# A change to a kernel

A Trainium2 kernel in Tile for eight cores. Each change is traced through the code before it is run; then its result is given, and at the end why.

## The inputs

From the reference program:

~~~python
kernel_name = 'mk_xattn_seq_d1_seqx_r4_e59146'
~~~

The reference program's inputs, by name, type and shape, before any split over the cores:

~~~text
x: bfloat16 [8, 512, 256]
ctx_1024: bfloat16 [8, 1601, 256]
L0_xattn_Wq: bfloat16 [256, 256]
L0_xattn_bq: bfloat16 [256]
L0_xattn_Wk: bfloat16 [256, 256]
L0_xattn_bk: bfloat16 [256]
L0_xattn_Wv: bfloat16 [256, 256]
L0_xattn_bv: bfloat16 [256]
L0_xattn_Wo: bfloat16 [256, 256]
L0_xattn_bo: bfloat16 [256]
L0_xattn_ln_g: bfloat16 [256]
L0_xattn_ln_b: bfloat16 [256]
~~~

## The kernel

This version passes the check below.

~~~python
from concourse import mybir
from concourse.libnrt import PhysicalAddress, logical_to_physical_core_id
from concourse.masks import make_identity
from concourse.kernels.custom_comms.operand import get_peer_info
BF = mybir.dt.bfloat16
F32 = mybir.dt.float32
ALU = mybir.AluOpType
ACTF = mybir.ActivationFunctionType
ET = mybir.EngineType
N = 512
D = 256
S = 1601
KT = 13
TAIL = S - 12 * 128
SPLITS = [(0, 2), (2, 2)]
def input_shard_spec():
    b = ("core_a", "core_b", "hbm")
    return {"x": (b, None, None), "ctx_1024": (b, None, None)}
def kernel(tc, ins, outs):
    nc = tc.nc
    out = outs[0]
    x, ctx = ins["x"], ins["ctx_1024"]
    W = {k: ins["L0_xattn_" + k] for k in ("Wq", "bq", "Wk", "bk", "Wv", "bv", "Wo", "bo", "ln_g", "ln_b")}
    with (
        tc.sbuf_pool(name="const", bufs=1) as cp,
        tc.sbuf_pool(name="ptile", bufs=8) as pp,
        tc.sbuf_pool(name="work", bufs=3) as wp,
        tc.psum_pool(name="ps", bufs=3) as sps,
        tc.psum_pool(name="pa", bufs=2) as aps,
    ):
        every = cp.tile([128, 8, 4, D], BF, name="every")
        with tc.collective(replica_groups=[list(range(8))], shared_outs=[every[:]], sems=len(SPLITS)) as cc:
            body(tc, nc, cc, out, x, ctx, W, every, cp, pp, wp, sps, aps)
def body(tc, nc, cc, out, x, ctx, W, every, cp, pp, wp, sps, aps):
    x_sb = cp.tile([128, 4, D], BF, name="x_sb")
    nc.sync.dma_start(out=x_sb[:], in_=x[0].rearrange("(p t) d -> p t d", t=4))
    c_sb = cp.tile([128, KT, D], BF, name="c_sb")
    wq_sb = cp.tile([128, 2, D], BF, name="wq_sb")
    wk_sb = cp.tile([128, 2, D], BF, name="wk_sb")
    wv_sb = cp.tile([128, 2, D], BF, name="wv_sb")
    nc.scalar.dma_start(out=wq_sb[:], in_=W["Wq"][:, :].rearrange("(k p) n -> p k n", p=128))
    cmain = ctx[0][0:1536, :].rearrange("(p t) d -> p t d", t=12)
    nc.sync.dma_start(out=c_sb[:, 0:4], in_=cmain[:, 0:4])
    nc.scalar.dma_start(out=wk_sb[:], in_=W["Wk"][:, :].rearrange("(k p) n -> p k n", p=128))
    nc.sync.dma_start(out=c_sb[:, 4:12], in_=cmain[:, 4:12])
    nc.sync.dma_start(out=c_sb[0:TAIL, 12], in_=ctx[0][1536:S, :])
    nc.scalar.dma_start(out=wv_sb[:], in_=W["Wv"][:, :].rearrange("(k p) n -> p k n", p=128))
    bq_p = cp.tile([128, 4], BF, name="bq_p")
    bk_p = cp.tile([128, 4], BF, name="bk_p")
    wo_p = cp.tile([128, 4, D], BF, name="wo_p")
    nc.gpsimd.memset(bq_p[:], 0.0)
    nc.gpsimd.memset(bk_p[:], 1.0)
    ident = cp.tile([128, 128], BF, name="ident")
    make_identity(nc, ident[:])
    wqp = cp.tile([128, 2, 16, 32], BF, name="wqp")
    wkp = cp.tile([128, 2, 16, 32], BF, name="wkp")
    nc.vector.memset(wqp[:], 0.0)
    nc.vector.memset(wkp[:], 0.0)
    nc.gpsimd.memset(wo_p[:], 0.0)
    v_p = cp.tile([128, KT, 16, 32], BF, name="v_p")
    nc.gpsimd.memset(v_p[:], 1.0)
    for b, t in (("bq", bq_p), ("bk", bk_p)):
        src = W[b][:].rearrange("(g j d) -> j d g", j=4, d=16)
        for j in range(4):
            nc.gpsimd.dma_start(out=t[32 * j:32 * j + 16, :], in_=src[j])
    bv_b = cp.tile([128, D], BF, name="bv_b")
    g_b = cp.tile([128, D], BF, name="g_b")
    b_b = cp.tile([128, D], BF, name="b_b")
    nc.scalar.dma_start(out=bv_b[:], in_=W["bv"][:].partition_broadcast(128))
    wsrc = W["Wo"][:, :].rearrange("(g j d) n -> j d g n", j=4, d=16)
    for j in range(4):
        nc.gpsimd.dma_start(out=wo_p[32 * j:32 * j + 16], in_=wsrc[j])
    nc.gpsimd.dma_start(out=wo_p[16:17, 0, :], in_=W["bo"][:].unsqueeze(0))
    nc.gpsimd.dma_start(out=g_b[:], in_=W["ln_g"][:].partition_broadcast(128))
    nc.gpsimd.dma_start(out=b_b[:], in_=W["ln_b"][:].partition_broadcast(128))
    for (dst, srcw) in ((wqp, wq_sb), (wkp, wk_sb)):
        nc.vector.tensor_copy(dst[:, :, :, 0:16], srcw[:].rearrange("p k (h d) -> p k h d", d=16))
    xT = cp.tile([128, 2, 4, 128], BF, name="xT")
    ps = sps.tile([128, 2, 4, 128], BF, name="s", tag="s")
    for k in range(2):
        for t in range(4):
            nc.tensor.transpose(ps[:, k, t, :], x_sb[:, t, 128 * k:128 * k + 128], ident[:])
    nc.vector.tensor_copy(xT[:], ps[:])
    QT = cp.tile([128, 4, 512], BF, name="QT")
    KTt = cp.tile([128, 4, KT * 128], BF, name="KTt")
    cT = cp.tile([128, 2, KT, 128], BF, name="cT")
    def q_proj(g0):
        ps = sps.tile([128, 2, 512], F32, name="s", tag="s")
        for i in range(2):
            for k in range(2):
                nc.tensor.matmul(ps[:, i], lhsT=wqp[:, k, 4 * (g0 + i):4 * (g0 + i) + 4, :], rhs=xT[:, k], start=(k == 0), stop=(k == 1))
        for i in range(2):
            nc.vector.tensor_scalar(QT[:, g0 + i], ps[:, i], bq_p[:, g0 + i:g0 + i + 1], 0.25, op0=ALU.add, op1=ALU.mult)
    def c_transpose(t0, nt):
        ps = sps.tile([128, 2, nt, 128], BF, name="s", tag="s")
        for k in range(2):
            for t in range(nt):
                rows = TAIL if t0 + t == 12 else 128
                nc.tensor.transpose(ps[:, k, t, 0:rows], c_sb[0:rows, t0 + t, 128 * k:128 * k + 128], ident[0:rows, 0:rows])
        if t0 == 12:
            nc.vector.tensor_copy(cT[:, :, 12, 0:TAIL], ps[:, :, 0, 0:TAIL])
        else:
            nc.vector.tensor_copy(cT[:, :, t0:t0 + nt], ps[:])
    def k_proj(g, t0, nt, eng):
        cols = (nt - 1) * 128 + (TAIL if t0 + nt == KT else 128)
        ps = sps.tile([128, 1024], F32, name="s", tag="s")
        for c0 in range(0, cols, 512):
            w = min(512, cols - c0)
            for k in range(2):
                nc.tensor.matmul(ps[:, c0:c0 + w], lhsT=wkp[:, k, 4 * g:4 * g + 4, :],
                                 rhs=cT[:, k].rearrange("p t c -> p (t c)")[:, t0 * 128 + c0:t0 * 128 + c0 + w], start=(k == 0), stop=(k == 1))
        dst = KTt[:, g, t0 * 128:t0 * 128 + cols]
        if eng == "act":
            nc.scalar.activation(dst, ps[:, 0:cols], ACTF.Identity, bias=bkf[:, g:g + 1])
        else:
            nc.vector.tensor_scalar(dst, ps[:, 0:cols], bk_p[:, g:g + 1], None, op0=ALU.add)
    def v_proj(t0, nt):
        ps = sps.tile([128, nt, D], F32, name="s", tag="s")
        for t in range(nt):
            rows = TAIL if t0 + t == 12 else 128
            for k in range(2):
                nc.tensor.matmul(ps[0:rows, t], lhsT=cT[:, k, t0 + t, 0:rows], rhs=wv_sb[:, k], start=(k == 0), stop=(k == 1))
        for t in range(nt):
            rows = TAIL if t0 + t == 12 else 128
            nc.vector.tensor_tensor(v_p[0:rows, t0 + t, :, 0:16], ps[0:rows, t].rearrange("p (h d) -> p h d", d=16),
                                    bv_b[0:rows].rearrange("p (h d) -> p h d", d=16), op=ALU.add)
    bkf = cp.tile([128, 4], F32, name="bkf")
    nc.vector.tensor_copy(bkf[:], bk_p[:])
    q_proj(0)
    c_transpose(0, 4)
    k_proj(0, 0, 4, "dve")
    c_transpose(4, 4)
    c_transpose(8, 4)
    c_transpose(12, 1)
    k_proj(0, 4, 8, "dve")
    k_proj(0, 12, 1, "dve")
    for t in range(0, 12, 4):
        v_proj(t, 4)
    v_proj(12, 1)
    q_proj(2)
    def k_rest(g):
        k_proj(g, 0, 8, "dve")
        k_proj(g, 8, 5, "dve")
    attnT = cp.tile([128, 4, 512], BF, name="attnT")
    kps = [(0, 2), (2, 2), (4, 2), (6, 2), (8, 2), (10, 2), (12, 1)]
    def score(g, q0, w, kt0, nk, hp):
        rows = TAIL if kt0 == 12 else 128
        ps = sps.tile([128, 2, nk, w], F32, name="s", tag="s", padded_shape=None) if False else sps.tile([128, 2, 512], F32, name="s", tag="s")
        p = pp.tile([128, 2, nk, w], BF, name=f"p{nk}", tag="p")
        for i in range(nk):
            for hh in range(2):
                j = 2 * hp + hh
                k0 = (kt0 + i) * 128
                nc.tensor.matmul(ps[0:rows, hh, i * w:(i + 1) * w], lhsT=KTt[32 * j:32 * j + 32, g, k0:k0 + rows],
                                 rhs=QT[32 * j:32 * j + 32, g, q0:q0 + w], start=True, stop=True, tile_position=(32 * j, 0))
        nc.scalar.activation(p[0:rows].rearrange("p h k w -> p h (k w)"), ps[0:rows, :, 0:nk * w], ACTF.Exp)
        return p
    def av(g, acc, w, kt0, nk, ptiles):
        rows = TAIL if kt0 == 12 else 128
        for i in range(nk):
            for j in range(4):
                nc.tensor.matmul(acc[32 * j:32 * j + 32, 0:w], lhsT=v_p[0:rows, kt0 + i, 4 * g + j, :],
                                 rhs=ptiles[j // 2][0:rows, j % 2, i], start=(kt0 + i == 0), stop=(kt0 + i == 12), tile_position=(0, 32 * j))
    def finish(g, acc, q0, w):
        den = wp.tile([128, 512], F32, name="den", tag="den")
        nc.vector.stream_shuffle(den[:, 0:w], acc[:, 0:w], [16] * 32)
        rec = wp.tile([128, 512], F32, name="rec", tag="rec")
        nc.vector.reciprocal(rec[:, 0:w], den[:, 0:w])
        nc.vector.tensor_tensor(attnT[:, g, q0:q0 + w], acc[:, 0:w], rec[:, 0:w], op=ALU.mult)
    y = cp.tile([128, 4, D], BF, name="y")
    eps_t = cp.tile([128, 4], F32, name="eps_t")
    mhalf = cp.tile([128, 4], F32, name="mhalf")
    nc.gpsimd.memset(mhalf[:], -0.5)
    def epilogue(s, t0, nt):
        o = sps.tile([128, 4, D], F32, name="s", tag="s")
        r = wp.tile([128, 4, D], F32, name="r", tag="r")
        st = wp.tile([128, 4, 6], F32, name="st", tag="st")
        mv = wp.tile([128, 4, 2], F32, name="mv", tag="mv")
        rs = wp.tile([128, 4], F32, name="rs", tag="rs")
        for t in range(nt):
            for g in range(4):
                nc.tensor.matmul(o[:, t], lhsT=attnT[:, g, (t0 + t) * 128:(t0 + t + 1) * 128], rhs=wo_p[:, g], start=(g == 0), stop=(g == 3))
            nc.vector.tensor_tensor(r[:, t], o[:, t], x_sb[:, t0 + t], op=ALU.add)
            nc.vector.bn_stats(st[:, t], r[:, t])
            nc.vector.bn_aggr(mv[:, t], st[:, t])
        ve = wp.tile([128, 4], F32, name="ve", tag="ve")
        nc.vector.tensor_scalar(ve[:, 0:nt], mv[:, 0:nt, 1], 1e-5, None, op0=ALU.add)
        nc.gpsimd.tensor_tensor(rs[:, 0:nt], ve[:, 0:nt], mhalf[:, 0:nt], op=ALU.pow)
        for t in range(nt):
            u = wp.tile([128, D], F32, name="u", tag="u")
            nc.vector.scalar_tensor_tensor(u[:], r[:, t], mv[:, t, 0:1], g_b[:], op0=ALU.subtract, op1=ALU.mult)
            nc.vector.scalar_tensor_tensor(y[:, t0 + t], u[:], rs[:, t:t + 1], b_b[:], op0=ALU.mult, op1=ALU.add)
        ship(s, t0, nt)
    orow = out[:, :, :].rearrange("b (p t) d -> b p t d", t=4)
    def ship(s, t0, nt):
        tl = slice(t0, t0 + nt)
        for arm in tc.SwitchCoreId([ET.Pool, ET.SP], n=128):
            rank = arm.logical % 8
            base = arm.logical - rank
            if rank:
                peer = get_peer_info(arm.pa, _pa(arm, base))
                cc.remote_dma(every[:, rank, tl], y[:, tl], remote_sem=cc.sems[s], pid=peer.peer_pid,
                              routing_id=peer.peer_routing_id, dma_engine_mask=peer.peer_dma_mask)
            else:
                if s == 0:
                    cc.wait_entry_barrier(synchronizes=[every[:]])
                inc = 0
                for r in range(1, 8):
                    inc += get_peer_info(_pa(arm, base + r), arm.pa).peer_dma_mask.bit_count()
                cc.wait_inc(cc.sems[s], inc, acquire=[every[:]])
                nc.sync.dma_start(out=orow[0, :, tl], in_=y[:, tl])
                for r in range(1, 8):
                    nc.sync.dma_start(out=orow[r, :, tl], in_=every[:, r, tl])
    for s, (t0, nt) in enumerate(SPLITS):
        q0, w = t0 * 128, nt * 128
        units = [(g, kt0, nk) for g in range(4) for (kt0, nk) in kps]
        pend = None
        accs = {}
        for (g, kt0, nk) in units:
            if s == 0 and kt0 == 4 and g < 3:
                k_rest(g + 1)
            pt = [score(g, q0, w, kt0, nk, hp) for hp in range(2)]
            if pend is not None:
                do_av(av, finish, aps, accs, pend, q0, w)
            pend = (g, kt0, nk, pt)
        do_av(av, finish, aps, accs, pend, q0, w)
        epilogue(s, t0, nt)
def do_av(av, finish, aps, accs, pend, q0, w):
    g, kt0, nk, pt = pend
    if kt0 == 0:
        accs[g] = aps.tile([128, 512], F32, name="acc", tag="acc")
    av(g, accs[g], w, kt0, nk, pt)
    if kt0 == 12:
        finish(g, accs[g], q0, w)
def _pa(arm, logical):
    return PhysicalAddress.from_phys(logical_to_physical_core_id(logical, arm.node_id_4), node_id=arm.node_id_4)
~~~

## The check

Each version is built for the chip and then run in the instruction-level simulator with its race detector on. The run must end, and the outputs must be finite and agree with the reference within bounds. A version can fail by a data race, a semaphore race, a deadlock, NaN or inf, wrong values, a read of memory that it has not written, or a refusal by the build. The simulator fills memory that was never written with NaN and refuses most reads of bytes that still belong to an earlier tile. Tile gives a tile its slot at its first write; tiles of one tag take their slots in the order in which the code first writes them, while other ready work may be reordered; a deadlock over slots is found when the kernel is built.

## Change 1, to the kernel above

~~~diff
--- before.py
+++ after.py
@@ -4,6 +4,7 @@
 from concourse.kernels.custom_comms.operand import get_peer_info
 BF = mybir.dt.bfloat16
 F32 = mybir.dt.float32
+U32 = mybir.dt.uint32
 ALU = mybir.AluOpType
 ACTF = mybir.ActivationFunctionType
 ET = mybir.EngineType
@@ -12,7 +13,7 @@
 S = 1601
 KT = 13
 TAIL = S - 12 * 128
-SPLITS = [(0, 2), (2, 2)]
+SPLITS = [(0, 2), (2, 1), (3, 1)]
 def input_shard_spec():
     b = ("core_a", "core_b", "hbm")
     return {"x": (b, None, None), "ctx_1024": (b, None, None)}
@@ -23,129 +24,166 @@
     W = {k: ins["L0_xattn_" + k] for k in ("Wq", "bq", "Wk", "bk", "Wv", "bv", "Wo", "bo", "ln_g", "ln_b")}
     with (
         tc.sbuf_pool(name="const", bufs=1) as cp,
-        tc.sbuf_pool(name="ptile", bufs=8) as pp,
+        tc.sbuf_pool(name="ptile", bufs=16) as pp,
         tc.sbuf_pool(name="work", bufs=3) as wp,
         tc.psum_pool(name="ps", bufs=3) as sps,
-        tc.psum_pool(name="pa", bufs=2) as aps,
+        tc.psum_pool(name="pa", bufs=1) as aps,
+        tc.psum_pool(name="pm", bufs=1) as mps,
     ):
         every = cp.tile([128, 8, 4, D], BF, name="every")
         with tc.collective(replica_groups=[list(range(8))], shared_outs=[every[:]], sems=len(SPLITS)) as cc:
-            body(tc, nc, cc, out, x, ctx, W, every, cp, pp, wp, sps, aps)
-def body(tc, nc, cc, out, x, ctx, W, every, cp, pp, wp, sps, aps):
+            body(tc, nc, cc, out, x, ctx, W, every, cp, pp, wp, sps, aps, mps)
+def body(tc, nc, cc, out, x, ctx, W, every, cp, pp, wp, sps, aps, mps):
     x_sb = cp.tile([128, 4, D], BF, name="x_sb")
-    nc.sync.dma_start(out=x_sb[:], in_=x[0].rearrange("(p t) d -> p t d", t=4))
     c_sb = cp.tile([128, KT, D], BF, name="c_sb")
     wq_sb = cp.tile([128, 2, D], BF, name="wq_sb")
     wk_sb = cp.tile([128, 2, D], BF, name="wk_sb")
     wv_sb = cp.tile([128, 2, D], BF, name="wv_sb")
+    brow = cp.tile([1, 2, 16, 32], BF, name="brow")
+    bv_b = cp.tile([128, D], BF, name="bv_b")
+    g_b = cp.tile([128, D], BF, name="g_b")
+    b_b = cp.tile([128, D], BF, name="b_b")
+    wo_p = cp.tile([128, 4, D], BF, name="wo_p")
+    xs = x[0].rearrange("(p t) d -> p t d", t=4)
+    cmain = ctx[0][0:1536, :].rearrange("(p t) d -> p t d", t=12)
+    nc.sync.dma_start(out=x_sb[:, 0:2], in_=xs[:, 0:2])
     nc.scalar.dma_start(out=wq_sb[:], in_=W["Wq"][:, :].rearrange("(k p) n -> p k n", p=128))
-    cmain = ctx[0][0:1536, :].rearrange("(p t) d -> p t d", t=12)
-    nc.sync.dma_start(out=c_sb[:, 0:4], in_=cmain[:, 0:4])
+    nc.sync.dma_start(out=c_sb[:, 0:2], in_=cmain[:, 0:2])
     nc.scalar.dma_start(out=wk_sb[:], in_=W["Wk"][:, :].rearrange("(k p) n -> p k n", p=128))
-    nc.sync.dma_start(out=c_sb[:, 4:12], in_=cmain[:, 4:12])
+    nc.sync.dma_start(out=c_sb[:, 2:6], in_=cmain[:, 2:6])
+    nc.sync.dma_start(out=c_sb[:, 6:12], in_=cmain[:, 6:12])
     nc.sync.dma_start(out=c_sb[0:TAIL, 12], in_=ctx[0][1536:S, :])
-    nc.scalar.dma_start(out=wv_sb[:], in_=W["Wv"][:, :].rearrange("(k p) n -> p k n", p=128))
-    bq_p = cp.tile([128, 4], BF, name="bq_p")
-    bk_p = cp.tile([128, 4], BF, name="bk_p")
-    wo_p = cp.tile([128, 4, D], BF, name="wo_p")
-    nc.gpsimd.memset(bq_p[:], 0.0)
-    nc.gpsimd.memset(bk_p[:], 1.0)
+    nc.vector.memset(brow[:, 0], 0.0)
+    nc.vector.memset(brow[:, 1], 1.0)
+    nc.gpsimd.dma_start(out=brow[:, 0, :, 0:16], in_=W["bq"][:].rearrange("(o h d) -> o h d", o=1, d=16))
+    nc.gpsimd.dma_start(out=brow[:, 1, :, 0:16], in_=W["bk"][:].rearrange("(o h d) -> o h d", o=1, d=16))
+    nc.sync.dma_start(out=wv_sb[:], in_=W["Wv"][:, :].rearrange("(k p) n -> p k n", p=128))
+    nc.sync.dma_start(out=bv_b[:], in_=W["bv"][:].partition_broadcast(128))
+    nc.sync.dma_start(out=x_sb[:, 2:4], in_=xs[:, 2:4])
     ident = cp.tile([128, 128], BF, name="ident")
     make_identity(nc, ident[:])
     wqp = cp.tile([128, 2, 16, 32], BF, name="wqp")
     wkp = cp.tile([128, 2, 16, 32], BF, name="wkp")
-    nc.vector.memset(wqp[:], 0.0)
-    nc.vector.memset(wkp[:], 0.0)
+    warm = cp.tile([128, 8], F32, name="warm")
+    nc.vector.memset(warm[:], 0.0)
+    nc.scalar.activation(warm[:], warm[:], ACTF.Exp)
+    nc.vector.memset(wqp[:].rearrange("p k h d -> p (k h d)").bitcast(U32), 0)
+    nc.vector.memset(wkp[:].rearrange("p k h d -> p (k h d)").bitcast(U32), 0)
+    v_p = cp.tile([128, KT, 16, 32], BF, name="v_p")
+    for t in range(0, 12, 4):
+        nc.gpsimd.memset(v_p[:, t:t + 4, :, 16:32], 1.0)
+    nc.gpsimd.memset(v_p[:, 12, :, 16:32], 1.0)
     nc.gpsimd.memset(wo_p[:], 0.0)
-    v_p = cp.tile([128, KT, 16, 32], BF, name="v_p")
-    nc.gpsimd.memset(v_p[:], 1.0)
-    for b, t in (("bq", bq_p), ("bk", bk_p)):
-        src = W[b][:].rearrange("(g j d) -> j d g", j=4, d=16)
-        for j in range(4):
-            nc.gpsimd.dma_start(out=t[32 * j:32 * j + 16, :], in_=src[j])
-    bv_b = cp.tile([128, D], BF, name="bv_b")
-    g_b = cp.tile([128, D], BF, name="g_b")
-    b_b = cp.tile([128, D], BF, name="b_b")
-    nc.scalar.dma_start(out=bv_b[:], in_=W["bv"][:].partition_broadcast(128))
+    mhalf = cp.tile([128, 4], F32, name="mhalf")
+    nc.gpsimd.memset(mhalf[:], -0.5)
     wsrc = W["Wo"][:, :].rearrange("(g j d) n -> j d g n", j=4, d=16)
     for j in range(4):
-        nc.gpsimd.dma_start(out=wo_p[32 * j:32 * j + 16], in_=wsrc[j])
-    nc.gpsimd.dma_start(out=wo_p[16:17, 0, :], in_=W["bo"][:].unsqueeze(0))
-    nc.gpsimd.dma_start(out=g_b[:], in_=W["ln_g"][:].partition_broadcast(128))
-    nc.gpsimd.dma_start(out=b_b[:], in_=W["ln_b"][:].partition_broadcast(128))
-    for (dst, srcw) in ((wqp, wq_sb), (wkp, wk_sb)):
-        nc.vector.tensor_copy(dst[:, :, :, 0:16], srcw[:].rearrange("p k (h d) -> p k h d", d=16))
+        nc.sync.dma_start(out=wo_p[32 * j:32 * j + 16], in_=wsrc[j])
+    nc.sync.dma_start(out=wo_p[16:17, 0, :], in_=W["bo"][:].unsqueeze(0))
+    nc.sync.dma_start(out=g_b[:], in_=W["ln_g"][:].partition_broadcast(128))
+    nc.sync.dma_start(out=b_b[:], in_=W["ln_b"][:].partition_broadcast(128))
+    def wpad(dst, src, h0, h1):
+        nc.vector.tensor_copy(dst[:, :, h0:h1, 0:16], src[:].rearrange("p k (h d) -> p k h d", d=16)[:, :, h0:h1])
     xT = cp.tile([128, 2, 4, 128], BF, name="xT")
-    ps = sps.tile([128, 2, 4, 128], BF, name="s", tag="s")
-    for k in range(2):
-        for t in range(4):
-            nc.tensor.transpose(ps[:, k, t, :], x_sb[:, t, 128 * k:128 * k + 128], ident[:])
-    nc.vector.tensor_copy(xT[:], ps[:])
     QT = cp.tile([128, 4, 512], BF, name="QT")
     KTt = cp.tile([128, 4, KT * 128], BF, name="KTt")
     cT = cp.tile([128, 2, KT, 128], BF, name="cT")
-    def q_proj(g0):
-        ps = sps.tile([128, 2, 512], F32, name="s", tag="s")
+    bias_f = cp.tile([128, 2, 4], F32, name="bias_f")
+    def bank(shape, dt=F32, early=False):
+        if early:
+            return sps.tile(shape, dt, name="s", tag="s", padded_shape=None)
+        return mps.tile(shape, dt, name="m", tag="m")
+    def bias_cols():
+        ps = bank([128, 2, 4])
         for i in range(2):
-            for k in range(2):
-                nc.tensor.matmul(ps[:, i], lhsT=wqp[:, k, 4 * (g0 + i):4 * (g0 + i) + 4, :], rhs=xT[:, k], start=(k == 0), stop=(k == 1))
-        for i in range(2):
-            nc.vector.tensor_scalar(QT[:, g0 + i], ps[:, i], bq_p[:, g0 + i:g0 + i + 1], 0.25, op0=ALU.add, op1=ALU.mult)
-    def c_transpose(t0, nt):
-        ps = sps.tile([128, 2, nt, 128], BF, name="s", tag="s")
+            for g in range(4):
+                nc.tensor.matmul(ps[:, i, g:g + 1], lhsT=brow[0:1, i, 4 * g:4 * g + 4, :], rhs=ident[0:1, 0:1], start=True, stop=True)
+        nc.vector.tensor_copy(bias_f[:], ps[:])
+    def x_transpose(t0, nt, early=False):
+        ps = bank([128, 2, nt, 128], BF, early)
+        for k in range(2):
+            for t in range(nt):
+                nc.tensor.transpose(ps[:, k, t, :], x_sb[:, t0 + t, 128 * k:128 * k + 128], ident[:])
+        nc.vector.tensor_copy(xT[:, :, t0:t0 + nt], ps[:])
+    def q_proj(g, t0, nt, early=False):
+        ps = bank([128, nt * 128], F32, early)
+        for k in range(2):
+            nc.tensor.matmul(ps[:], lhsT=wqp[:, k, 4 * g:4 * g + 4, :], rhs=xT[:, k, t0:t0 + nt], start=(k == 0), stop=(k == 1))
+        nc.vector.tensor_scalar(QT[:, g, t0 * 128:(t0 + nt) * 128], ps[:], bias_f[:, 0, g:g + 1], 0.25, op0=ALU.add, op1=ALU.mult)
+    def c_transpose(t0, nt, early=False, eng="dve"):
+        ps = bank([128, 2, nt, 128], BF, early)
         for k in range(2):
             for t in range(nt):
                 rows = TAIL if t0 + t == 12 else 128
                 nc.tensor.transpose(ps[:, k, t, 0:rows], c_sb[0:rows, t0 + t, 128 * k:128 * k + 128], ident[0:rows, 0:rows])
-        if t0 == 12:
-            nc.vector.tensor_copy(cT[:, :, 12, 0:TAIL], ps[:, :, 0, 0:TAIL])
+        w = TAIL if t0 == 12 else 128
+        if eng == "act":
+            nc.scalar.copy(cT[:, :, t0:t0 + nt, 0:w], ps[:, :, :, 0:w])
         else:
-            nc.vector.tensor_copy(cT[:, :, t0:t0 + nt], ps[:])
-    def k_proj(g, t0, nt, eng):
+            nc.vector.tensor_copy(cT[:, :, t0:t0 + nt, 0:w], ps[:, :, :, 0:w])
+    def k_proj(g, t0, nt, early=False, eng="dve"):
         cols = (nt - 1) * 128 + (TAIL if t0 + nt == KT else 128)
-        ps = sps.tile([128, 1024], F32, name="s", tag="s")
-        for c0 in range(0, cols, 512):
-            w = min(512, cols - c0)
-            for k in range(2):
-                nc.tensor.matmul(ps[:, c0:c0 + w], lhsT=wkp[:, k, 4 * g:4 * g + 4, :],
-                                 rhs=cT[:, k].rearrange("p t c -> p (t c)")[:, t0 * 128 + c0:t0 * 128 + c0 + w], start=(k == 0), stop=(k == 1))
+        ps = bank([128, cols], F32, early)
+        for k in range(2):
+            nc.tensor.matmul(ps[:], lhsT=wkp[:, k, 4 * g:4 * g + 4, :],
+                             rhs=cT[:, k].rearrange("p t c -> p (t c)")[:, t0 * 128:t0 * 128 + cols], start=(k == 0), stop=(k == 1))
         dst = KTt[:, g, t0 * 128:t0 * 128 + cols]
         if eng == "act":
-            nc.scalar.activation(dst, ps[:, 0:cols], ACTF.Identity, bias=bkf[:, g:g + 1])
+            nc.scalar.activation(dst, ps[:], ACTF.Identity, bias=bias_f[:, 1, g:g + 1])
         else:
-            nc.vector.tensor_scalar(dst, ps[:, 0:cols], bk_p[:, g:g + 1], None, op0=ALU.add)
+            nc.vector.tensor_scalar(dst, ps[:], bias_f[:, 1, g:g + 1], None, op0=ALU.add)
     def v_proj(t0, nt):
-        ps = sps.tile([128, nt, D], F32, name="s", tag="s")
-        for t in range(nt):
-            rows = TAIL if t0 + t == 12 else 128
+        ps = bank([128, nt, D])
+        rows = TAIL if t0 == 12 else 128
+        for t in range(nt):
             for k in range(2):
                 nc.tensor.matmul(ps[0:rows, t], lhsT=cT[:, k, t0 + t, 0:rows], rhs=wv_sb[:, k], start=(k == 0), stop=(k == 1))
         for t in range(nt):
-            rows = TAIL if t0 + t == 12 else 128
             nc.vector.tensor_tensor(v_p[0:rows, t0 + t, :, 0:16], ps[0:rows, t].rearrange("p (h d) -> p h d", d=16),
                                     bv_b[0:rows].rearrange("p (h d) -> p h d", d=16), op=ALU.add)
-    bkf = cp.tile([128, 4], F32, name="bkf")
-    nc.vector.tensor_copy(bkf[:], bk_p[:])
-    q_proj(0)
-    c_transpose(0, 4)
-    k_proj(0, 0, 4, "dve")
-    c_transpose(4, 4)
-    c_transpose(8, 4)
-    c_transpose(12, 1)
-    k_proj(0, 4, 8, "dve")
-    k_proj(0, 12, 1, "dve")
-    for t in range(0, 12, 4):
-        v_proj(t, 4)
-    v_proj(12, 1)
-    q_proj(2)
-    def k_rest(g):
-        k_proj(g, 0, 8, "dve")
-        k_proj(g, 8, 5, "dve")
+    wpad(wqp, wq_sb, 0, 4)
+    bias_cols()
+    x_transpose(0, 2, early=True)
+    c_transpose(0, 2, early=True, eng="act")
+    wpad(wkp, wk_sb, 0, 4)
+    q_proj(0, 0, 2, early=True)
+    k_proj(0, 0, 2, early=True, eng="act")
+    c_transpose(2, 2, early=True, eng="act")
+    k_proj(0, 2, 2, early=True)
+    def rest_pads():
+        wpad(wqp, wq_sb, 4, 16)
+        wpad(wkp, wk_sb, 4, 16)
+    tasks = []
+    done = {("q", 0), ("k", 0, 0), ("k", 0, 1), ("k", 0, 2), ("k", 0, 3)}
+    def add(f, *a):
+        tasks.append((f, a))
+    def run_task():
+        f, a = tasks.pop(0)
+        f(*a)
+        if f is q_proj and a[1] == 0:
+            done.add(("q", a[0]))
+        if f is k_proj:
+            for i in range(a[2]):
+                done.add(("k", a[0], a[1] + i))
+    add(c_transpose, 4, 4); add(k_proj, 0, 4, 4)
+    add(v_proj, 0, 2); add(v_proj, 2, 2)
+    add(c_transpose, 8, 4); add(k_proj, 0, 8, 4)
+    add(v_proj, 4, 2); add(v_proj, 6, 2)
+    add(c_transpose, 12, 1); add(k_proj, 0, 12, 1)
+    add(v_proj, 8, 2); add(v_proj, 10, 2)
+    add(v_proj, 12, 1); add(rest_pads)
+    add(x_transpose, 2, 2); add(q_proj, 1, 0, 4)
+    for g in (1, 2, 3):
+        if g > 1:
+            add(q_proj, g, 0, 4)
+        for t in range(0, 12, 4):
+            add(k_proj, g, t, 4)
+        add(k_proj, g, 12, 1)
+    add(q_proj, 0, 2, 2)
     attnT = cp.tile([128, 4, 512], BF, name="attnT")
-    kps = [(0, 2), (2, 2), (4, 2), (6, 2), (8, 2), (10, 2), (12, 1)]
     def score(g, q0, w, kt0, nk, hp):
         rows = TAIL if kt0 == 12 else 128
-        ps = sps.tile([128, 2, nk, w], F32, name="s", tag="s", padded_shape=None) if False else sps.tile([128, 2, 512], F32, name="s", tag="s")
+        ps = sps.tile([128, 2, 512], F32, name="s", tag="s")
         p = pp.tile([128, 2, nk, w], BF, name=f"p{nk}", tag="p")
         for i in range(nk):
             for hh in range(2):
@@ -155,43 +193,44 @@
                                  rhs=QT[32 * j:32 * j + 32, g, q0:q0 + w], start=True, stop=True, tile_position=(32 * j, 0))
         nc.scalar.activation(p[0:rows].rearrange("p h k w -> p h (k w)"), ps[0:rows, :, 0:nk * w], ACTF.Exp)
         return p
+    acc_t = aps.tile([128, 2, 256], F32, name="acc")
+    nacc = [0]
     def av(g, acc, w, kt0, nk, ptiles):
         rows = TAIL if kt0 == 12 else 128
         for i in range(nk):
             for j in range(4):
-                nc.tensor.matmul(acc[32 * j:32 * j + 32, 0:w], lhsT=v_p[0:rows, kt0 + i, 4 * g + j, :],
+                nc.tensor.matmul(acc[32 * j:32 * j + 32], lhsT=v_p[0:rows, kt0 + i, 4 * g + j, :],
                                  rhs=ptiles[j // 2][0:rows, j % 2, i], start=(kt0 + i == 0), stop=(kt0 + i == 12), tile_position=(0, 32 * j))
     def finish(g, acc, q0, w):
-        den = wp.tile([128, 512], F32, name="den", tag="den")
-        nc.vector.stream_shuffle(den[:, 0:w], acc[:, 0:w], [16] * 32)
-        rec = wp.tile([128, 512], F32, name="rec", tag="rec")
+        den = wp.tile([128, 256], F32, name="den", tag="den")
+        nc.vector.stream_shuffle(den[:, 0:w], acc, [16] * 32)
+        rec = wp.tile([128, 256], F32, name="rec", tag="rec")
         nc.vector.reciprocal(rec[:, 0:w], den[:, 0:w])
-        nc.vector.tensor_tensor(attnT[:, g, q0:q0 + w], acc[:, 0:w], rec[:, 0:w], op=ALU.mult)
-    y = cp.tile([128, 4, D], BF, name="y")
-    eps_t = cp.tile([128, 4], F32, name="eps_t")
-    mhalf = cp.tile([128, 4], F32, name="mhalf")
-    nc.gpsimd.memset(mhalf[:], -0.5)
+        nc.vector.tensor_tensor(attnT[:, g, q0:q0 + w], acc, rec[:, 0:w], op=ALU.mult)
     def epilogue(s, t0, nt):
-        o = sps.tile([128, 4, D], F32, name="s", tag="s")
-        r = wp.tile([128, 4, D], F32, name="r", tag="r")
-        st = wp.tile([128, 4, 6], F32, name="st", tag="st")
-        mv = wp.tile([128, 4, 2], F32, name="mv", tag="mv")
-        rs = wp.tile([128, 4], F32, name="rs", tag="rs")
-        for t in range(nt):
+        o = mps.tile([128, 2, D], F32, name="m", tag="m")
+        st = wp.tile([128, 2, 6], F32, name="st", tag="st")
+        mv = wp.tile([128, 2, 2], F32, name="mv", tag="mv")
+        rs = wp.tile([128, 2], F32, name="rs", tag="rs")
+        ve = wp.tile([128, 2], F32, name="ve", tag="ve")
+        for t in range(nt):
+            nc.tensor.matmul(o[:, t], lhsT=ident[:], rhs=x_sb[:, t0 + t], start=True, stop=False)
             for g in range(4):
-                nc.tensor.matmul(o[:, t], lhsT=attnT[:, g, (t0 + t) * 128:(t0 + t + 1) * 128], rhs=wo_p[:, g], start=(g == 0), stop=(g == 3))
-            nc.vector.tensor_tensor(r[:, t], o[:, t], x_sb[:, t0 + t], op=ALU.add)
-            nc.vector.bn_stats(st[:, t], r[:, t])
+                nc.tensor.matmul(o[:, t], lhsT=attnT[:, g, (t0 + t) * 128:(t0 + t + 1) * 128], rhs=wo_p[:, g], start=False, stop=(g == 3))
+        for t in range(nt):
+            nc.vector.bn_stats(st[:, t], o[:, t])
             nc.vector.bn_aggr(mv[:, t], st[:, t])
-        ve = wp.tile([128, 4], F32, name="ve", tag="ve")
         nc.vector.tensor_scalar(ve[:, 0:nt], mv[:, 0:nt, 1], 1e-5, None, op0=ALU.add)
         nc.gpsimd.tensor_tensor(rs[:, 0:nt], ve[:, 0:nt], mhalf[:, 0:nt], op=ALU.pow)
+        us = []
         for t in range(nt):
             u = wp.tile([128, D], F32, name="u", tag="u")
-            nc.vector.scalar_tensor_tensor(u[:], r[:, t], mv[:, t, 0:1], g_b[:], op0=ALU.subtract, op1=ALU.mult)
-            nc.vector.scalar_tensor_tensor(y[:, t0 + t], u[:], rs[:, t:t + 1], b_b[:], op0=ALU.mult, op1=ALU.add)
+            nc.vector.scalar_tensor_tensor(u[:], o[:, t], mv[:, t, 0:1], g_b[:], op0=ALU.subtract, op1=ALU.mult)
+            us.append(u)
+        for t in range(nt):
+            nc.vector.scalar_tensor_tensor(every[:, 0, t0 + t], us[t][:], rs[:, t:t + 1], b_b[:], op0=ALU.mult, op1=ALU.add)
         ship(s, t0, nt)
-    orow = out[:, :, :].rearrange("b (p t) d -> b p t d", t=4)
+    orow = out[:, :, :].rearrange("b (p t) d -> p b t d", t=4)
     def ship(s, t0, nt):
         tl = slice(t0, t0 + nt)
         for arm in tc.SwitchCoreId([ET.Pool, ET.SP], n=128):
@@ -199,7 +238,7 @@
             base = arm.logical - rank
             if rank:
                 peer = get_peer_info(arm.pa, _pa(arm, base))
-                cc.remote_dma(every[:, rank, tl], y[:, tl], remote_sem=cc.sems[s], pid=peer.peer_pid,
+                cc.remote_dma(every[:, rank, tl], every[:, 0, tl], remote_sem=cc.sems[s], pid=peer.peer_pid,
                               routing_id=peer.peer_routing_id, dma_engine_mask=peer.peer_dma_mask)
             else:
                 if s == 0:
@@ -208,29 +247,39 @@
                 for r in range(1, 8):
                     inc += get_peer_info(_pa(arm, base + r), arm.pa).peer_dma_mask.bit_count()
                 cc.wait_inc(cc.sems[s], inc, acquire=[every[:]])
-                nc.sync.dma_start(out=orow[0, :, tl], in_=y[:, tl])
-                for r in range(1, 8):
-                    nc.sync.dma_start(out=orow[r, :, tl], in_=every[:, r, tl])
+                for t in range(t0, t0 + nt):
+                    nc.sync.dma_start(out=orow[:, :, t], in_=every[:, :, t])
+    LAG = 2
     for s, (t0, nt) in enumerate(SPLITS):
         q0, w = t0 * 128, nt * 128
+        step = 512 // w
+        kps = [(k, step) for k in range(0, 12, step)] + [(12, 1)]
         units = [(g, kt0, nk) for g in range(4) for (kt0, nk) in kps]
-        pend = None
+        pend = []
         accs = {}
+        def pop():
+            g, kt0, nk, pt = pend.pop(0)
+            if kt0 == 0:
+                accs[g] = acc_t[:, nacc[0] % 2, 0:w]
+                nacc[0] += 1
+            av(g, accs[g], w, kt0, nk, pt)
+            if kt0 == 12:
+                finish(g, accs[g], q0, w)
         for (g, kt0, nk) in units:
-            if s == 0 and kt0 == 4 and g < 3:
-                k_rest(g + 1)
+            while ("q", g) not in done or ("k", g, kt0 + nk - 1) not in done:
+                run_task()
             pt = [score(g, q0, w, kt0, nk, hp) for hp in range(2)]
-            if pend is not None:
-                do_av(av, finish, aps, accs, pend, q0, w)
-            pend = (g, kt0, nk, pt)
-        do_av(av, finish, aps, accs, pend, q0, w)
+            pend.append((g, kt0, nk, pt))
+            if s == 0:
+                for _ in range(2 if g == 0 else 1):
+                    if tasks:
+                        run_task()
+            if len(pend) > LAG:
+                pop()
+        while tasks:
+            run_task()
+        while pend:
+            pop()
         epilogue(s, t0, nt)
-def do_av(av, finish, aps, accs, pend, q0, w):
-    g, kt0, nk, pt = pend
-    if kt0 == 0:
-        accs[g] = aps.tile([128, 512], F32, name="acc", tag="acc")
-    av(g, accs[g], w, kt0, nk, pt)
-    if kt0 == 12:
-        finish(g, accs[g], q0, w)
 def _pa(arm, logical):
     return PhysicalAddress.from_phys(logical_to_physical_core_id(logical, arm.node_id_4), node_id=arm.node_id_4)
~~~

### Trace

1. Hunks in order.
   - U32 alias. SPLITS becomes (0,2),(2,1),(3,1), so there are 3 semaphores.
   - Pools: `ptile` 16; `pa` 1 buffer; new `pm` 1 buffer.
   - Loads cut up and moved. `brow` [1,2,16,32] replaces `bq_p`/`bk_p`. Zeroing goes through `bitcast(U32)`. `v_p` gets 1.0 only in columns 16:32. `warm` is new.
   - Projections go through `bank` (tags "s" or "m"), with `bias_cols` and ACT evacuations.
   - A task queue with a `done` set.
   - One `acc_t` with two halves in one bank.
   - The epilogue adds x on TensorE and reads `o` in PSUM. `y` becomes `every[:, 0]`.
   - Output DMAs `orow[:, :, t]` from `every[:, :, t]`. The AV lag becomes 2.

2. PSUM space. The largest "s" tile is [128,2,512] F32, 4 KiB or two banks; three make 6. `acc_t` is 2*256*4 = 2048 bytes, one bank. The largest "m" tiles are 2048 bytes: `[128, 512]` F32, `[128,2,4,128]` BF, `[128,2,256]` F32. Total 8 banks of 8. SBUF: `ptile` is 16*2 KiB = 32 KiB, `every` 16 KiB, and the large constants are about 13 KiB or less each, so the total is far from the limit. It fits exactly in PSUM.

3. Do `bias_cols` give the old biases? `brow[:, 0]` is set to 0.0 and `brow[:, 1]` to 1.0, then the DMAs overwrite d 0:16. Each matmul has K=1, stationary [1,128] and moving `ident[0:1, 0:1]`, which is 1. Column g at partition 32*j+d receives b[(4g+j)*16+d], as `bq_p` held. Padding is 0 for q and 1 for k. Eight `start=True` matmuls share one bank; the Trainium skill's PSUM page says a first matmul clears bits over the bank and not data, and nothing accumulates here. All eight columns are written before `tensor_copy(bias_f[:], ps[:])`. Closed.

4. Unwritten bytes.
   - `v_p` columns 0:16 are now written only by `v_proj`; for tile 12 only rows 0:65. `av` reads `v_p[0:rows, ...]` with rows = 65 there. Closed by that slice.
   - `cT[:, :, 12:13, 0:65]` is copied from `ps[:, :, :, 0:65]`, which the transposes wrote. `k_proj(g, 12, 1)` has cols = 65 and reads 1536:1601. Closed.
   - `wqp` and `wkp` are 1024 BF elements per partition, so 512 words are zeroed and all is covered. `wpad` fills heads 0:4 early and 4:16 in `rest_pads`.

5. Is every task in program order before its use? Split 0 has w=256, step=2, units 0,2,4,6,8,10,12.
   - Before the loop: Q for group 0, columns 0:256, and K tiles 0..3.
   - Unit 0 runs `c_transpose(4,4)`, `k_proj(0,4,4)`. Unit 2 runs V for 0..3.
   - Unit 4 scores K 4,5 (done), runs the second transpose and K for 8..11, then pops unit 0, needing V 0,1 (done).
   - Unit 6 runs V 4..7 and pops unit 2. Unit 8 runs tile 12 and pops unit 4. Unit 10 runs V 8..11 and pops 6. Unit 12 runs V 12 and `rest_pads`, and pops 8.
   - Group 1, unit 0: the while loop runs `x_transpose(2,2)`, `q_proj(1,0,4)`, `k_proj(1,0,4)`; then pops 10. The next pop is 12, with V 12 done.
   - Middle: at group 2 unit 0, K tiles 0..11 for group 2 are already queued out, and tile 12 follows at once.
   - Last: `q_proj(0,2,2)` runs at the end of group 2, before split 1 reads QT columns 256:384 of group 0.

   `run_task` on `rest_pads` has an empty argument tuple, and both tests compare `f` first, so no index error arises. Closed.

6. Slot deadlock? With one "m" slot, each task's tile is released by its own evacuation. A task reads only DMA data, constants and results of earlier tasks. `o` in "m" waits on `attnT`, whose scores use "s" and whose accumulators use `pa`; no later "m" tile is needed. Early `q_proj` in "s" waits for `bias_f`, made from the first "m" tile with no "s" need. Probability tiles: at most 3 pending units times 2 = 6 of 16. A score's "s" slot frees after its Exp, which needs only a "p" slot. No cycle.

7. Does the shared bank of `acc_t` lose sums? Group g writes half nacc%2. Could group g+1's `start` clear bits of an open group? `pop` is a FIFO, so unit 12 of group g and `finish` precede unit 0 of group g+1 in program order; the Trainium skill says matmuls start and complete in order. When the clear comes, group g has ended and its data remain. The four j matmuls sit in different quadrants. DVE reading half 0 while TensorE starts half 1 is the same bank in one tile; Tile's bank tracking serializes two engines on one bank. Reuse of half 0 by group g+2 is tracked as a write after read. Closed.

8. Score in split 1: w=128, step=4, kps (0,4),(4,4),(8,4),(12,1). Columns reach 4*128 = 512, one bank per hh, so the two row tiles stay in separate banks. `p` is [128,2,4,128], 2 KiB, as before. K check `("k", g, kt0+3)` holds.

9. Epilogue. `ident.T @ x_sb[:, t0+t]` is x exactly; it starts the group, and four Wo matmuls add. `o[:, 1]` starts after `o[:, 0]` is complete, so clearing its bits is harmless. `scalar_tensor_tensor` has one PSUM tensor `o[:, t]`, one SBUF tensor `g_b` and an SBUF pointer scalar: a single PSUM tensor input, legal. All start at partition 0. `us` holds at most two of three `u` slots. For nt=1 only `o[:, 0]` is written and read.

10. Sharing through `every`. Each core's DVE writes `every[:, 0, t]`; peers write rank 0's slots 1..7, so bytes are disjoint. A sender reads its own slot 0, ordered by Tile after the DVE write. On rank 0, `acquire=[every[:]]` follows the DVE write, and the output DMA reads all eight slots of t after it. Could a split 1 remote write at t=2 hit split 0's reads at t=0,1? The strided read `every[:, :, t]` names only its own t, so the elements are disjoint although the spans interleave.

11. Does the new local write close a cycle? In split 1, DVE on rank 0 may wait on split 0's `wait_inc` and reads, since the acquire names all of `every`. Those need peers' first sends, which need rank 0 to have opened the collective, already done before split 0. Peers wait on nothing later from rank 0. Each split has its own semaphore, with inc summed over seven masks. Closed.

12. Output layout: "p b t d" indexed `[:, :, t]` gives [128,8,256], equal to `every[:, :, t]`. Rows p*4+t agree with x loading. ACT copies and Identity activations read PSUM and write SBUF, legal. `padded_shape=None` was previously only in a dead branch; whether the builder takes it is not shown.

13. Weighing: no fault was followed to a failure. The riskiest new access is the DVE write to `every[:, 0, t0 + t]` beside remote traffic, closed by `every[:, rank, tl]` with rank nonzero. The accumulator halves close through the FIFO `pop`. Residual doubt is the builder's handling of the shared tile and of `padded_shape`. The forecast is a pass.

Verdict before the run: it passes the check (chance of passing: 77 in 100).

### Result

The version passed the check.

## Why change 1 passed

A near version read memory that it had not written, or went out of bounds:

~~~text
concourse.bass_interp.WorkerFailure: Worker process crashed during simulation: 1 (exit code 1), 2 (exit code 1), 3 (exit code 1), 4 (exit code 1), 5 (exit code 1), 6 (exit code 1), 7 (exit code 1), 8 (exit code 1)
Worker 1 raised RuntimeError: Attempt to read data for sbuf tensor KTt_169 (id: 25) accessed memory that's uninitialized
(The other workers' errors are in this exception's `raised`, and on stderr.)
~~~

From that version to this one:

~~~diff
--- before.py
+++ after.py
@@ -155,6 +155,15 @@
         wpad(wkp, wk_sb, 4, 16)
     tasks = []
+    done = {("q", 0), ("k", 0, 0), ("k", 0, 1), ("k", 0, 2), ("k", 0, 3)}
     def add(f, *a):
         tasks.append((f, a))
+    def run_task():
+        f, a = tasks.pop(0)
+        f(*a)
+        if f is q_proj and a[1] == 0:
+            done.add(("q", a[0]))
+        if f is k_proj:
+            for i in range(a[2]):
+                done.add(("k", a[0], a[1] + i))
     add(c_transpose, 4, 4); add(k_proj, 0, 4, 4)
     add(v_proj, 0, 2); add(v_proj, 2, 2)
@@ -258,4 +267,6 @@
                 finish(g, accs[g], q0, w)
         for (g, kt0, nk) in units:
+            while ("q", g) not in done or ("k", g, kt0 + nk - 1) not in done:
+                run_task()
             pt = [score(g, q0, w, kt0, nk, hp) for hp in range(2)]
             pend.append((g, kt0, nk, pt))
@@ -263,11 +274,9 @@
                 for _ in range(2 if g == 0 else 1):
                     if tasks:
-                        f, a = tasks.pop(0)
-                        f(*a)
+                        run_task()
             if len(pend) > LAG:
                 pop()
         while tasks:
-            f, a = tasks.pop(0)
-            f(*a)
+            run_task()
         while pend:
             pop()
~~~

The easiest break is a score that runs ahead of its projection. The 31 queued tasks drain at a fixed pace: two per unit in group 0 and one after that. Group 0 has seven units, so 14 tasks are gone when group 1 begins, the last being `rest_pads`. The score of group 1, unit 0 needs `q_proj(1, 0, 4)` and `k_proj(1, 0, 4)`, the 16th and 17th tasks.

What keeps it right is `while ("q", g) not in done or ("k", g, kt0 + nk - 1) not in done:`. There it runs three tasks: `x_transpose`, `q_proj` and `k_proj`. From then on one task per unit is enough. Group 2 opens with 24 tasks done, its K tiles 0 to 11 among them; group 3 opens with all 31 done.

The near version lacks that line and pops tasks by pace alone. Its message, a read of uninitialized `KTt_169`, fits the group 1 score reading `KTt[..., g, ...]` before any `k_proj` for group 1. The message does not name the reading instruction, but only the matmuls in `score` read `KTt`, and every group 0 score finds its K tiles written, so the first such read is that score. The rule comes from the code and the message: Tile orders a read after writes already traced, and a write issued later in the code cannot supply it.

The trace in hindsight. The forecast was right. Step 5 decided it: "the while loop runs `x_transpose(2,2)`, `q_proj(1,0,4)`, `k_proj(1,0,4)`", which a recount of 14 tasks after group 0 confirms. Step 13 ranked the write to `every` as the riskiest access, while the near version's run shows that the score guard was the line under strain. The pass settles, for the build and simulator, the open doubts in steps 12 and 13: `padded_shape=None` is accepted and the sharing of `every` is not reported as a race. It settles nothing about the chip. Step 11's "may wait" can be made firm: `cc.wait_inc` itself holds no engine, but this core's later reads and writes of the acquired buffer wait for the count, so rank 0's split 1 write to `every[:, 0, t0 + t]` does wait for split 0's count, and it closes no cycle, as the step argues.

To carry over. When straight-line projections become a paced task queue, count the tasks drained before the first consumer of each group, and look for a guard that runs the missing producers before that consumer is issued.
